# A change to a kernel

A Trainium2 kernel in raw Bass. Each change is traced through the code before it is run; then its result is given, and at the end why.

## The inputs

The reference program's inputs, by name, type and shape:

~~~text
x: float32 [32, 64, 512]
ctx_1024: float32 [32, 64, 128]
g_xattn: float32 [1]
g_ffn: float32 [1]
L0_xattn_Wq: float32 [64, 64]
L0_xattn_Wk: float32 [64, 64]
L0_xattn_Wv: float32 [64, 64]
L0_xattn_Wskip: float32 [64, 64]
L0_ffn_up: float32 [16, 32, 128]
L0_ffn_down: float32 [16, 128, 32]
L0_ffn_perm: int32 [512]
~~~

## The kernel

This version passes the check below.

~~~python
from contextlib import ExitStack
import concourse.bass as bass
from concourse import mybir
from concourse.alu_op_type import AluOpType as ALU
ACT = mybir.ActivationFunctionType
AX = mybir.AxisListType
F32 = mybir.dt.float32
F32R = mybir.dt.float32r
I32 = mybir.dt.int32
U32 = mybir.dt.uint32
EPS = 1e-5
def build_block(nc, x_head, x_rest, ctx, perm, gates, wq, wk, wv_t, wskip_t, up, down, out):
    P = 128
    N, HEAD_ROWS = x_head.shape
    ROWS = HEAD_ROWS + x_rest.shape[1]
    M = ctx.shape[1]
    C = wq.shape[0]
    HEADS, DH, MH = up.shape
    NT = N // P
    PAIRS = ROWS // P
    CH = 512
    CHUNKS = ROWS // CH
    PPC = CH // P
    HPT = P // DH
    UNIT = 2 * 2 * M
    SCALE = 1.0 / float(C) ** 0.5
    es = ExitStack()
    def sb(name, shape, dt=F32):
        return es.enter_context(nc.sbuf_tensor(name, shape, dt))
    def sem(name):
        return es.enter_context(nc.semaphore(name))
    with es:
        xt = sb("xt", [P, NT, ROWS])
        x_rows = sb("x_rows", [P, PAIRS, N])
        stack = sb("stack", [P, 2 * NT, ROWS], F32R)
        x_stage = [sb(f"x_stage{s}", [P, NT, P]) for s in range(2)]
        ctx_stage = [sb(f"ctx_stage{s}", [P, M]) for s in range(2)]
        xn = [sb(f"xn{s}", [P, N]) for s in range(2)]
        x1 = [sb(f"x1_{s}", [P, N]) for s in range(2)]
        xn2 = [sb(f"xn2_{s}", [P, N]) for s in range(2)]
        kq = [sb(f"kq{s}", [P, 2, M]) for s in range(2)]
        vt = [sb(f"vt{s}", [P, 2, C]) for s in range(2)]
        probs = [sb(f"probs{h}", [P, 4, M]) for h in range(2)]
        pn = [[sb(f"pn{s}_{h}", [P, 4, M]) for h in range(2)] for s in range(2)]
        probs_t = [sb(f"probs_t{s}", [P, 2, NT, P]) for s in range(2)]
        high = [sb(f"high{s}", [P, NT, P], F32R) for s in range(2)]
        low = [sb(f"low{s}", [P, NT, P], F32R) for s in range(2)]
        neg_max = [sb(f"neg_max{h}", [P, 4]) for h in range(2)]
        sums = [sb(f"sums{h}", [P, 4]) for h in range(2)]
        inv_sum = [sb(f"inv_sum{h}", [P, 4]) for h in range(2)]
        bn1 = sb("bn1", [P, 6])
        bn2 = sb("bn2", [P, 6])
        stats1 = [sb(f"stats1_{s}", [P, 2]) for s in range(2)]
        stats2 = [sb(f"stats2_{s}", [P, 2]) for s in range(2)]
        var1 = sb("var1", [P, 1])
        var2 = sb("var2", [P, 1])
        rstd1 = [sb(f"rstd1_{s}", [P, 1]) for s in range(2)]
        rstd2 = [sb(f"rstd2_{s}", [P, 1]) for s in range(2)]
        minus_half = sb("minus_half", [P, 1])
        eps = sb("eps", [P, 1])
        ident = sb("ident", [P, P])
        perm_sb = sb("perm_sb", [P, NT], I32)
        out_index = sb("out_index", [P, CHUNKS, NT], I32)
        gates_sb = sb("gates_sb", [P, 2])
        tanh_g = sb("tanh_g", [P, 2])
        wq_sb = sb("wq_sb", [C, C])
        wk_sb = sb("wk_sb", [C, 2, C])
        wkq = sb("wkq", [P, 2, C])
        wv_raw = sb("wv_raw", [P, 2, C])
        wv_sb = sb("wv_sb", [P, 2 * C])
        ws_raw = sb("ws_raw", [P, 2, C])
        ws_sb = sb("ws_sb", [P, 2 * C])
        up_raw = sb("up_raw", [P, HEADS, MH])
        up_high = sb("up_high", [P, HEADS, MH], F32R)
        up_low = sb("up_low", [P, HEADS, MH], F32R)
        down_sb = sb("down_sb", [P, HEADS, DH])
        x_flat = x_rows[:, :, :].rearrange("p a n -> p (a n)")
        hidden = [x_flat[:, g * CH:(g + 1) * CH] for g in range(2 * HPT)]
        result = [x_flat[:, (2 * HPT + g) * CH:(2 * HPT + g + 1) * CH] for g in range(4)]
        bank = [es.enter_context(nc.psum_tensor(f"bank{b}", [P, 512], F32)) for b in range(8)]
        score_bank = bank[0:2]
        probs_t_bank = bank[2:4]
        x1_bank, x_bank, mix_bank, x1t_bank = bank[4:8]
        up_bank = bank[0:4]
        down_bank = [x1_bank, x_bank]
        s_perm = sem("perm_loaded")
        s_wkq = sem("wkq_loaded")
        s_gates = sem("gates_loaded")
        s_wvs = sem("wv_wskip_loaded")
        s_up = sem("up_loaded")
        s_down = sem("down_loaded")
        s_zero = sem("dve_zeroed")
        s_ident = sem("identity_made")
        s_half = sem("constants_set")
        s_index = sem("index_made")
        s_tanh = sem("tanh_made")
        s_wkq_mm = sem("wkq_multiplied")
        s_wkq_sb = sem("wkq_ready")
        s_wvs_sb = sem("wv_wskip_ready")
        s_up_high = sem("up_high_ready")
        s_up_low = sem("up_low_ready")
        s_down_sb = sem("down_ready")
        s_head = sem("x_head_gathered")
        s_rest = sem("x_rest_gathered")
        s_xstage = [sem(f"x_staged{s}") for s in range(2)]
        s_cstage = [sem(f"ctx_staged{s}") for s in range(2)]
        s_t0 = sem("x_transposed")
        s_xevac = sem("x_rows_stored")
        s_bn1a = sem("bn1_done")
        s_st1 = sem("stats1_done")
        s_var1 = sem("var1_done")
        s_rstd1 = sem("rstd1_done")
        s_xn = sem("xn_ready")
        s_kqv = sem("kq_v_multiplied")
        s_kqv_sb = sem("kq_v_stored")
        s_score = sem("scores_ready")
        s_max = sem("max_ready")
        s_exp = sem("exp_done")
        s_inv = sem("inv_sum_ready")
        s_pn = sem("probs_normalised")
        s_pt = sem("probs_transposed")
        s_pt_sb = [sem(f"probs_t_stored{h}") for h in range(2)]
        s_att = sem("attention_done")
        s_x1 = sem("x1_ready")
        s_bn2a = sem("bn2_done")
        s_st2 = sem("stats2_done")
        s_var2 = sem("var2_done")
        s_rstd2 = sem("rstd2_ready")
        s_xn2 = sem("xn2_ready")
        s_x1t = sem("x1_transposed")
        s_x1t_sb = sem("x1_t_stored")
        s_xn2t = sem("xn2_transposed")
        s_high = sem("high_ready")
        s_low = sem("low_ready")
        s_stack = [sem(f"stacked{s}") for s in range(2)]
        s_upmm = sem("up_multiplied")
        s_gelu = sem("gelu_done")
        s_downmm = sem("down_multiplied")
        s_res = sem("result_ready")
        s_out = [sem(f"result_stored{g}") for g in range(4)]
        block = es.enter_context(nc.Block())
        def pipeline(engine, step):
            for i in range(-1, 4):
                step(i, i % 2)
            with engine.Fori(2, PAIRS // 2 - 1) as k:
                for s in range(2):
                    step(2 * k + s, s)
            for i in range(PAIRS - 2, PAIRS + 2):
                step(i, i % 2)
        def has(q):
            return not isinstance(q, int) or 0 <= q < PAIRS
        def past(q, least):
            return not isinstance(q, int) or q >= least
        def pair_rows(q):
            return bass.ds(q * P, P)
        def staged(q, s):
            return 8 * (q - s) + 16
        def store_probs_t(engine, copy, q, s, h):
            if has(q):
                engine.wait_ge(s_pt, 2 * q + h + 1)
                if past(q, 2):
                    engine.wait_ge(s_att, q - 1)
                copy(probs_t[s][:, :, 2 * h:2 * h + 2, :].rearrange("m b t n -> m b (t n)"),
                     probs_t_bank[h][:, :].rearrange("m (b n) -> m b n", b=2)).then_inc(s_pt_sb[h], 1)
        @block.sync
        def _(sp):
            sp.dma_start(perm_sb[:, :], perm).then_inc(s_perm, 16)
            sp.dma_start(wq_sb[:, :], wq).then_inc(s_wkq, 16)
            sp.dma_start(gates_sb[:, :], gates.to_broadcast([P, 2])).then_inc(s_gates, 16)
            def stage(q, s):
                if has(q):
                    if past(q, 2):
                        sp.wait_ge(s_t0, q - 1)
                    sp.wait_ge(s_head if isinstance(q, int) and q < PPC else s_rest, 16 * NT)
                    sp.dma_start(x_stage[s][:, :, :], xt[:, :, pair_rows(q)]).then_inc(s_xstage[s], 16)
                    if past(q, 2):
                        sp.wait_ge(s_kqv, q - 1)
                    sp.dma_start(ctx_stage[s][:, :], ctx[pair_rows(q), :]).then_inc(s_cstage[s], 16)
            def step(i, s):
                if isinstance(i, int) and i == -1:
                    stage(0, 0)
                    for b in range(2):
                        half = slice(b * C, (b + 1) * C)
                        sp.dma_start(wv_raw[half, b, :], wv_t).then_inc(s_wvs, 16)
                        sp.dma_start(ws_raw[half, b, :], wskip_t).then_inc(s_wvs, 16)
                    stage(1, 1)
                    sp.wait_ge(s_zero, 1)
                    for b in range(2):
                        for r in range(2):
                            rows = slice(b * 2 * DH + r * DH, b * 2 * DH + (r + 1) * DH)
                            sp.dma_start(up_raw[rows, r::2, :], up[r::2, :, :].rearrange("h d m -> d h m"))\
                              .then_inc(s_up, 16)
                    sp.dma_start(down_sb[:, :, :], down.rearrange("h m d -> m h d")).then_inc(s_down, 16)
                    return
                stage(i + 2, s)
                if has(i - 2):
                    q = i - 2
                    sp.wait_ge(s_low, q + 1)
                    lo, hi = slice(0, 2 * DH), slice(2 * DH, P)
                    for dst, src, first in ((lo, (high, lo), 0), (hi, (low, lo), 0),
                                            (lo, (high, hi), 1), (hi, (low, hi), 1)):
                        part, rows = src
                        sp.dma_start(stack[dst, first::2, pair_rows(q)].bitcast(F32), part[s][rows, :, :].bitcast(F32))\
                          .then_inc(s_stack[s], 16)
            pipeline(sp, step)
        @block.gpsimd
        def _(pool):
            pool.wait_ge(s_perm, 16)
            for t in range(NT):
                pool.indirect_dma_start(
                    xt[:, t, 0:HEAD_ROWS], None, x_head,
                    bass.IndirectOffsetOnAxis(ap=perm_sb[:, t:t + 1].bitcast(U32), axis=0)).then_inc(s_head, 16)
            pool.memset(ident[:, :], 0.0).then_inc(s_ident, 1)
            pool.memset(minus_half[:, :], -0.5).then_inc(s_half, 1)
            pool.memset(eps[:, :], EPS).then_inc(s_half, 1)
            pool.wait_ge(s_ident, 1)
            pool.affine_select(out=ident[:, :], in_=ident[:, :], compare_op=ALU.not_equal, fill=1.0,
                               base=0, pattern=[[-1, P]], channel_multiplier=1).then_inc(s_ident, 1)
            for t in range(NT):
                pool.indirect_dma_start(
                    xt[:, t, HEAD_ROWS:ROWS], None, x_rest,
                    bass.IndirectOffsetOnAxis(ap=perm_sb[:, t:t + 1].bitcast(U32), axis=0)).then_inc(s_rest, 16)
            pool.wait_ge(s_half, 2)
            def rstd(var, stats, to, done_var, done, q):
                pool.tensor_tensor(var[:, :], stats[:, 1:2], eps[:, :], ALU.add).then_inc(done_var, 1)
                pool.wait_ge(done_var, q + 1)
                pool.tensor_tensor(to[:, :], var[:, :], minus_half[:, :], ALU.pow).then_inc(done, 1)
            def normalise(q, s, h):
                if has(q):
                    pool.wait_ge(s_inv, 2 * q + h + 1)
                    if past(q, 2):
                        pool.wait_ge(s_pt, 2 * q + h - 3)
                    pool.tensor_tensor(pn[s][h][:, :, :], probs[h][:, :, :],
                                       inv_sum[h][:, :].unsqueeze(2).to_broadcast([P, 4, M]),
                                       ALU.mult).then_inc(s_pn, 1)
            def step(i, s):
                normalise(i, s, 0)
                if has(i + 1):
                    q, o = i + 1, 1 - s
                    pool.wait_ge(s_st1, q + 1)
                    rstd(var1, stats1[o], rstd1[o], s_var1, s_rstd1, q)
                normalise(i, s, 1)
                if has(i - 1):
                    q, o = i - 1, 1 - s
                    pool.wait_ge(s_st2, q + 1)
                    if past(q, 2):
                        pool.wait_ge(s_xn2t, q - 1)
                    rstd(var2, stats2[o], rstd2[o], s_var2, s_rstd2, q)
                    pool.wait_ge(s_half, 2)
                    pool.wait_ge(s_rstd2, q + 1)
                    pool.tensor_scalar(xn2[o][:, :], x1[o][:, :], stats2[o][:, 0:1], rstd2[o][:, 0:1],
                                       ALU.subtract, ALU.mult).then_inc(s_xn2, 1)
            pipeline(pool, step)
            pool.wait_ge(s_index, CHUNKS)
            for c in range(CHUNKS):
                for t in range(NT):
                    tile = c * NT + t
                    pool.wait_ge(s_res, tile + 1)
                    pool.indirect_dma_start(
                        out, bass.IndirectOffsetOnAxis(ap=out_index[:, c, t:t + 1].bitcast(U32), axis=0),
                        result[tile % 4], None).then_inc(s_out[tile % 4], 16)
            for g in range(4):
                pool.wait_ge(s_out[g], 16 * CHUNKS * NT // 4)
        @block.tensor
        def _(pe):
            pe.wait_ge(s_ident, 2)
            pe.wait_ge(s_wkq, 48)
            pe.matmul(mix_bank[:, 0:C], wk_sb[:, :, :].rearrange("o b c -> o (b c)"), wq_sb[:, :],
                      start=True, stop=True).then_inc(s_wkq_mm, 1)
            def transposes(to, of, cols=P):
                for t in range(NT):
                    last = pe.transpose(to[:, t * P:(t + 1) * P], of(t), ident[:, :])
                return last
            def scores(q, s, h):
                if has(q):
                    if h == 0:
                        pe.wait_ge(s_xn, q + 1)
                        pe.wait_ge(s_kqv_sb, q + 1)
                    if past(q, 1):
                        pe.wait_ge(s_exp, 2 * q + h - 1)
                    for j in range(2):
                        t = 2 * h + j
                        last = pe.matmul(score_bank[h][:, j * 2 * M:(j + 1) * 2 * M], xn[s][:, t * P:(t + 1) * P],
                                         kq[s][:, :, :].rearrange("c b m -> c (b m)"), start=True, stop=True)
                    last.then_inc(s_score, 1)
            def probs_transposes(q, s, h):
                if has(q):
                    pe.wait_ge(s_pn, 2 * q + h + 1)
                    if past(q, 1):
                        pe.wait_ge(s_pt_sb[h], q)
                    for j in range(2):
                        for b in range(2):
                            at = (2 * b + j) * P
                            last = pe.transpose(probs_t_bank[h][:, at:at + P], pn[s][h][:, 2 * j + b, :], ident[:, :])
                    last.then_inc(s_pt, 1)
            def step(i, s):
                o = 1 - s
                scores(i, s, 0)
                probs_transposes(i - 1, o, 0)
                probs_transposes(i - 1, o, 1)
                if has(i + 1):
                    q = i + 1
                    pe.wait_ge(s_xstage[o], staged(q, o))
                    if past(q, 1):
                        pe.wait_ge(s_xevac, q)
                    transposes(x_bank, lambda t: x_stage[o][:, t, :]).then_inc(s_t0, 1)
                scores(i, s, 1)
                if has(i - 1):
                    q = i - 1
                    if past(q, 1):
                        pe.wait_ge(s_x1, q)
                    if not past(q, 1):
                        pe.wait_ge(s_wvs_sb, 2)
                    pe.matmul(x1_bank[:, :], ws_sb[:, :], xn[o][:, :], start=True, stop=False, skip_group_check=True)
                    pe.wait_ge(s_pt_sb[0], q + 1)
                    pe.wait_ge(s_pt_sb[1], q + 1)
                    for b in range(2):
                        last = pe.matmul(x1_bank[b * C:(b + 1) * C, :], vt[o][:, b, :],
                                         probs_t[o][:, b, :, :].rearrange("m t n -> m (t n)"),
                                         start=False, stop=True, skip_group_check=True)
                    last.then_inc(s_att, 1)
                if has(i + 1):
                    q = i + 1
                    pe.wait_ge(s_cstage[o], staged(q, o))
                    if past(q, 4):
                        pe.wait_ge(s_low, q - 3)
                    if not past(q, 1):
                        pe.wait_ge(s_wkq_sb, 2)
                        pe.wait_ge(s_wvs_sb, 2)
                    pe.matmul(mix_bank[:, 0:M], wkq[:, :, :].rearrange("c b e -> c (b e)"), ctx_stage[o][:, :],
                              start=True, stop=True)
                    pe.matmul(mix_bank[:, M:M + 2 * C], ctx_stage[o][:, :], wv_sb[:, :],
                              start=True, stop=True).then_inc(s_kqv, 1)
                if has(i - 2):
                    q = i - 2
                    pe.wait_ge(s_x1, q + 1)
                    if past(q, 1):
                        pe.wait_ge(s_x1t_sb, q)
                    transposes(x1t_bank, lambda t: x1[s][:, t * P:(t + 1) * P]).then_inc(s_x1t, 1)
                    pe.wait_ge(s_xn2, q + 1)
                    if has(q + 3):
                        pe.wait_ge(s_kqv_sb, q + 4)
                    else:
                        pe.wait_ge(s_low, q)
                    transposes(mix_bank, lambda t: xn2[s][:, t * P:(t + 1) * P]).then_inc(s_xn2t, 1)
            pipeline(pe, step)
            def up_tile(c, t):
                for h in range(t * HPT, (t + 1) * HPT):
                    if not isinstance(c, int) or c > 0 or h >= 4:
                        pe.wait_ge(s_gelu, c * HEADS + h - 3)
                    part = 2 * t + (h % HPT) // 2
                    for w, first in ((up_high, True), (up_low, False)):
                        last = pe.matmul(up_bank[h % 4][:, :], w[:, h, :], stack[:, part, bass.ds(c * CH, CH)],
                                         start=first, stop=not first)
                    last.then_inc(s_upmm, 1)
            def down_tile(c, t):
                pe.wait_ge(s_gelu, c * HEADS + (t + 1) * HPT)
                if not isinstance(c, int) or c > 0 or t >= 2:
                    pe.wait_ge(s_res, c * NT + t - 1)
                for g in range(HPT):
                    h = t * HPT + g
                    last = pe.matmul(down_bank[t % 2][g * DH:(g + 1) * DH, :], down_sb[:, h, :], hidden[h % (2 * HPT)],
                                     start=True, stop=True, skip_group_check=True)
                last.then_inc(s_downmm, 1)
            def chunk(c, last):
                for t in range(NT):
                    if t + 1 < NT:
                        up_tile(c, t + 1)
                    elif not last:
                        stacked(c + 1)
                        up_tile(c + 1, 0)
                    down_tile(c, t)
            def stacked(c):
                for s in range(2):
                    pe.wait_ge(s_stack[s], (c + 1) * (PPC // 2 * 4 * 16))
            pe.wait_ge(s_exp, 2 * PAIRS)
            pe.wait_ge(s_pt_sb[0], PAIRS)
            pe.wait_ge(s_pt_sb[1], PAIRS)
            pe.wait_ge(s_up_high, 1)
            pe.wait_ge(s_up_low, 1)
            stacked(0)
            up_tile(0, 0)
            pe.wait_ge(s_x1, PAIRS)
            pe.wait_ge(s_xevac, PAIRS)
            pe.wait_ge(s_down_sb, 1)
            chunk(0, False)
            with pe.Fori(1, CHUNKS - 1) as c:
                chunk(c, False)
            chunk(CHUNKS - 1, True)
        @block.scalar
        def _(act):
            for b in range(2):
                act.dma_start(wk_sb[:, b, :], wk).then_inc(s_wkq, 16)
            act.wait_ge(s_gates, 16)
            act.activation(tanh_g[:, :], gates_sb[:, :], ACT.Tanh).then_inc(s_tanh, 1)
            act.wait_ge(s_wkq_mm, 1)
            act.activation(wkq[0:C, 0, :], mix_bank[0:C, 0:C], ACT.Copy, scale=SCALE).then_inc(s_wkq_sb, 1)
            act.activation(wkq[C:P, 1, :], mix_bank[C:P, 0:C], ACT.Copy, scale=SCALE).then_inc(s_wkq_sb, 1)
            def exps(q, h):
                if has(q):
                    act.wait_ge(s_max, 2 * q + h + 1)
                    if past(q, 1):
                        act.wait_ge(s_pn, 2 * q + h - 1)
                    for g in range(4):
                        last = act.activation(probs[h][:, g, :], score_bank[h][:, g * M:(g + 1) * M], ACT.Exp,
                                              bias=neg_max[h][:, g:g + 1], accum_out=sums[h][:, g:g + 1])
                    last.then_inc(s_exp, 1)
            def step(i, s):
                o = 1 - s
                if has(i + 1):
                    act.wait_ge(s_t0, i + 2)
                    act.activation(x_rows[:, bass.ds(i + 1, 1), :],
                                   x_bank[:, :].rearrange("p (a n) -> p a n", a=1), ACT.Copy).then_inc(s_xevac, 1)
                exps(i, 0)
                store_probs_t(act, act.copy, i - 1, o, 1)
                if has(i + 1):
                    q = i + 1
                    act.wait_ge(s_kqv, q + 1)
                    if past(q, 2):
                        act.wait_ge(s_score, 2 * q - 2)
                        act.wait_ge(s_att, q - 1)
                    if not past(q, 1):
                        act.wait_ge(s_zero, 1)
                    for b in range(2):
                        half = slice(b * C, (b + 1) * C)
                        act.activation(kq[o][half, b, :], mix_bank[half, 0:M], ACT.Copy)
                    act.activation(vt[o][:, :, :].rearrange("m b c -> m (b c)"), mix_bank[:, M:M + 2 * C], ACT.Copy)\
                       .then_inc(s_kqv_sb, 1)
                exps(i, 1)
                if isinstance(i, int) and i == -1:
                    act.wait_ge(s_up, 64)
                    act.activation(up_high[:, :, :], up_raw[:, :, :], ACT.Copy).then_inc(s_up_high, 1)
                if has(i - 2):
                    q = i - 2
                    act.wait_ge(s_x1t, q + 1)
                    act.activation(xt[:, :, pair_rows(q)], x1t_bank[:, :].rearrange("p (t r) -> p t r", t=NT),
                                   ACT.Copy).then_inc(s_x1t_sb, 1)
                    act.wait_ge(s_xn2t, q + 1)
                    if past(q, 2):
                        act.wait_ge(s_stack[s], 32 * (q - s))
                    act.activation(high[s][:, :, :], mix_bank[:, :].rearrange("p (t r) -> p t r", t=NT),
                                   ACT.Copy).then_inc(s_high, 1)
            pipeline(act, step)
            act.wait_ge(s_x1, PAIRS)
            def gelus(c):
                for h in range(HEADS):
                    act.wait_ge(s_upmm, c * HEADS + h + 1)
                    if not isinstance(c, int) or h >= 2 * HPT:
                        act.wait_ge(s_downmm, c * NT + h // HPT - 1)
                    act.activation(hidden[h % (2 * HPT)], up_bank[h % 4][:, :], ACT.Gelu).then_inc(s_gelu, 1)
            gelus(0)
            with act.Fori(1, CHUNKS) as c:
                gelus(c)
        @block.vector
        def _(dve):
            dve.memset(kq[0][0:C, 1, :], 0.0)
            dve.memset(kq[0][C:P, 0, :], 0.0)
            dve.memset(kq[1][0:C, 1, :], 0.0)
            dve.memset(kq[1][C:P, 0, :], 0.0)
            for w in (wkq, wv_raw, ws_raw):
                dve.memset(w[0:C, 1, :], 0.0)
                dve.memset(w[C:P, 0, :], 0.0)
            dve.memset(up_raw[:, :, :], 0.0).then_inc(s_zero, 1)
            dve.wait_ge(s_zero, 1)
            dve.wait_ge(s_tanh, 1)
            dve.wait_ge(s_wvs, 64)
            for to, w in ((wv_sb, wv_raw), (ws_sb, ws_raw)):
                dve.tensor_scalar(to[:, :], w[:, :, :].rearrange("p b c -> p (b c)"), tanh_g[:, 0:1], None, ALU.mult)\
                   .then_inc(s_wvs_sb, 1)
            def maxima(q, h):
                if has(q):
                    dve.wait_ge(s_score, 2 * q + h + 1)
                    dve.tensor_reduce(neg_max[h][:, :], score_bank[h][:, :].rearrange("n (g m) -> n g m", g=4),
                                      AX.X, ALU.max, negate=True).then_inc(s_max, 1)
            def inverses(q, h):
                if has(q):
                    dve.wait_ge(s_exp, 2 * q + h + 1)
                    dve.reciprocal(inv_sum[h][:, :], sums[h][:, :]).then_inc(s_inv, 1)
            def moments(bn, stats, x, done_bn, done, q):
                dve.bn_stats(bn[:, :], x).then_inc(done_bn, 1)
                dve.wait_ge(s_zero, 1)
                dve.wait_ge(done_bn, q + 1)
                dve.bn_aggr(stats[:, :], bn[:, :]).then_inc(done, 1)
            def step(i, s):
                o = 1 - s
                maxima(i, 0)
                store_probs_t(dve, dve.tensor_copy, i - 1, o, 0)
                if has(i + 1):
                    q = i + 1
                    dve.wait_ge(s_xevac, q + 1)
                    if past(q, 2):
                        dve.wait_ge(s_xn, q - 1)
                    moments(bn1, stats1[o], x_rows[:, bass.ds(q, 1), :], s_bn1a, s_st1, q)
                inverses(i, 0)
                maxima(i, 1)
                if has(i + 1):
                    q = i + 1
                    dve.wait_ge(s_rstd1, q + 1)
                    if past(q, 2):
                        dve.wait_ge(s_att, q - 1)
                    dve.tensor_scalar(xn[o][:, :].rearrange("p (a n) -> p a n", a=1), x_rows[:, bass.ds(q, 1), :],
                                      stats1[o][:, 0:1], rstd1[o][:, 0:1], ALU.subtract, ALU.mult).then_inc(s_xn, 1)
                if has(i - 1):
                    q = i - 1
                    dve.wait_ge(s_att, q + 1)
                    if past(q, 2):
                        dve.wait_ge(s_x1t, q - 1)
                        dve.wait_ge(s_xn2, q - 1)
                    dve.tensor_tensor(x1[o][:, :].rearrange("p (a n) -> p a n", a=1), x_rows[:, bass.ds(q, 1), :],
                                      x1_bank[:, :].rearrange("p (a n) -> p a n", a=1), ALU.add).then_inc(s_x1, 1)
                    dve.wait_ge(s_x1, q + 1)
                    moments(bn2, stats2[o], x1[o][:, :], s_bn2a, s_st2, q)
                inverses(i, 1)
                if has(i - 2):
                    q = i - 2
                    dve.wait_ge(s_high, q + 1)
                    dve.tensor_tensor(low[s][:, :, :], mix_bank[:, :].rearrange("p (t r) -> p t r", t=NT),
                                      high[s][:, :, :].bitcast(F32), ALU.subtract).then_inc(s_low, 1)
                if isinstance(i, int) and i == -1:
                    dve.wait_ge(s_up_high, 1)
                    dve.tensor_tensor(up_low[:, :, :], up_raw[:, :, :], up_high[:, :, :].bitcast(F32), ALU.subtract)\
                       .then_inc(s_up_low, 1)
                    dve.wait_ge(s_down, 16)
                    dve.tensor_scalar(down_sb[:, :, :], down_sb[:, :, :], tanh_g[:, 1:2], None, ALU.mult)\
                       .then_inc(s_down_sb, 1)
                    for c in range(CHUNKS):
                        dve.tensor_scalar(out_index[:, c, :], perm_sb[:, :], float(c * N), None, ALU.add)\
                           .then_inc(s_index, 1)
            pipeline(dve, step)
            def results(c):
                for t in range(NT):
                    tile = c * NT + t
                    dve.wait_ge(s_downmm, tile + 1)
                    if not isinstance(c, int):
                        dve.wait_ge(s_out[t % 4], 16 * c)
                    dve.tensor_tensor(result[t % 4].rearrange("p (a r) -> p a r", a=1),
                                      down_bank[t % 2][:, :].rearrange("p (a r) -> p a r", a=1),
                                      xt[:, t:t + 1, bass.ds(c * CH, CH)], ALU.add).then_inc(s_res, 1)
            dve.wait_ge(s_x1t_sb, PAIRS)
            results(0)
            with dve.Fori(1, CHUNKS) as c:
                results(c)
def kernel(x, ctx_1024, g_xattn, g_ffn, L0_xattn_Wq, L0_xattn_Wk, L0_xattn_Wv, L0_xattn_Wskip,
           L0_ffn_up, L0_ffn_down, L0_ffn_perm):
    import numpy as np
    from concourse import bacc
    from concourse.bass_utils import run_bass_kernel_spmd
    batches, channels, n = x.shape
    rows = batches * channels
    head = 512
    xt = np.asarray(x).reshape(rows, n).T
    ins = {
        "x_head": xt[:, :head],
        "x_rest": xt[:, head:],
        "ctx": np.asarray(ctx_1024).reshape(rows, -1),
        "perm": np.asarray(L0_ffn_perm).astype(np.int32).reshape(n // 128, 128).T,
        "gates": np.concatenate([np.asarray(g_xattn), np.asarray(g_ffn)]).reshape(1, 2),
        "wq": L0_xattn_Wq,
        "wk": L0_xattn_Wk,
        "wv_t": np.asarray(L0_xattn_Wv).T,
        "wskip_t": np.asarray(L0_xattn_Wskip).T,
        "up": L0_ffn_up,
        "down": L0_ffn_down,
    }
    nc = bacc.Bacc("TRN2", target_bir_lowering=False, num_devices=1)
    arrays, args = {}, {}
    for name, a in ins.items():
        a = np.ascontiguousarray(a)
        arrays[f"in_{name}"] = a
        args[name] = nc.dram_tensor(f"in_{name}", a.shape, mybir.dt.from_np(a.dtype), kind="ExternalInput").ap()
    chunk = 512
    out = nc.dram_tensor("out_0", (rows // chunk * n, chunk), F32, kind="ExternalOutput").ap()
    build_block(nc, out=out, **args)
    r = run_bass_kernel_spmd(nc, [arrays], core_ids=[0])
    y = r.results[0]["out_0"].reshape(rows // chunk, n, chunk)
    return np.ascontiguousarray(y.transpose(0, 2, 1)).reshape(batches, channels, n)
~~~

## The check

Each version is built for the chip and then run in the instruction-level simulator with its race detector on. The run must end, and the outputs must be finite and agree with the reference within bounds. A version can fail by a data race, a semaphore race, a deadlock, NaN or inf, wrong values, a read of memory that it has not written, or a refusal by the build. The simulator fills memory that was never written with NaN and refuses most reads of bytes that still belong to an earlier tile. The race detector takes semaphore waits and drains, with what follows from them, as order. Queue order serves between TensorE's matmuls and transposes, except in the row-tile case below; on another engine it does not order a compute instruction's write after an earlier compute instruction's read, whatever the distance. It also counts as data races, when nothing orders them, two engines on one PSUM bank and 32-partition quadrant, reads included; two matmuls from different row tiles of one tiling mode into one bank and quadrant; and two Pool instructions in which different Q7 cores both read or both write the same 16 partitions, the cores being counted from each operand's start partition. A wait on an engine's compute instruction covers its earlier compute instructions. Most reads of SBUF or PSUM bytes last written under another tensor's name are refused, padding included.

## Change 1, to the kernel above

~~~diff
--- before.py
+++ after.py
@@ -23,6 +23,7 @@
     PPC = CH // P
     HPT = P // DH
     UNIT = 2 * 2 * M
+    UNSTAGED = 5
     SCALE = 1.0 / float(C) ** 0.5
     es = ExitStack()
     def sb(name, shape, dt=F32):
@@ -55,9 +56,11 @@
         var1 = sb("var1", [P, 1])
         var2 = sb("var2", [P, 1])
         rstd1 = [sb(f"rstd1_{s}", [P, 1]) for s in range(2)]
-        rstd2 = [sb(f"rstd2_{s}", [P, 1]) for s in range(2)]
+        rstd2 = sb("rstd2", [P, 1])
         minus_half = sb("minus_half", [P, 1])
+        minus_one = sb("minus_one", [P, 1])
         eps = sb("eps", [P, 1])
+        neg_mean2 = sb("neg_mean2", [P, 1])
         ident = sb("ident", [P, P])
         perm_sb = sb("perm_sb", [P, NT], I32)
         out_index = sb("out_index", [P, CHUNKS, NT], I32)
@@ -80,7 +83,7 @@
         bank = [es.enter_context(nc.psum_tensor(f"bank{b}", [P, 512], F32)) for b in range(8)]
         score_bank = bank[0:2]
         probs_t_bank = bank[2:4]
-        x1_bank, x_bank, mix_bank, x1t_bank = bank[4:8]
+        x1_bank, x_bank, kqv_bank, xn2_bank = bank[4:8]
         up_bank = bank[0:4]
         down_bank = [x1_bank, x_bank]
         s_perm = sem("perm_loaded")
@@ -125,6 +128,7 @@
         s_bn2a = sem("bn2_done")
         s_st2 = sem("stats2_done")
         s_var2 = sem("var2_done")
+        s_neg = sem("neg_mean2_ready")
         s_rstd2 = sem("rstd2_ready")
         s_xn2 = sem("xn2_ready")
         s_x1t = sem("x1_transposed")
@@ -145,7 +149,7 @@
             with engine.Fori(2, PAIRS // 2 - 1) as k:
                 for s in range(2):
                     step(2 * k + s, s)
-            for i in range(PAIRS - 2, PAIRS + 2):
+            for i in range(PAIRS - 2, PAIRS + 3):
                 step(i, i % 2)
         def has(q):
             return not isinstance(q, int) or 0 <= q < PAIRS
@@ -153,8 +157,8 @@
             return not isinstance(q, int) or q >= least
         def pair_rows(q):
             return bass.ds(q * P, P)
-        def staged(q, s):
-            return 8 * (q - s) + 16
+        def staged(q, s, first=0):
+            return 8 * (q - s - first) + 16
         def store_probs_t(engine, copy, q, s, h):
             if has(q):
                 engine.wait_ge(s_pt, 2 * q + h + 1)
@@ -169,10 +173,11 @@
             sp.dma_start(gates_sb[:, :], gates.to_broadcast([P, 2])).then_inc(s_gates, 16)
             def stage(q, s):
                 if has(q):
-                    if past(q, 2):
-                        sp.wait_ge(s_t0, q - 1)
-                    sp.wait_ge(s_head if isinstance(q, int) and q < PPC else s_rest, 16 * NT)
-                    sp.dma_start(x_stage[s][:, :, :], xt[:, :, pair_rows(q)]).then_inc(s_xstage[s], 16)
+                    if past(q, UNSTAGED):
+                        if past(q, UNSTAGED + 2):
+                            sp.wait_ge(s_t0, q - 1)
+                        sp.wait_ge(s_rest, 16 * NT)
+                        sp.dma_start(x_stage[s][:, :, :], xt[:, :, pair_rows(q)]).then_inc(s_xstage[s], 16)
                     if past(q, 2):
                         sp.wait_ge(s_kqv, q - 1)
                     sp.dma_start(ctx_stage[s][:, :], ctx[pair_rows(q), :]).then_inc(s_cstage[s], 16)
@@ -193,34 +198,35 @@
                     sp.dma_start(down_sb[:, :, :], down.rearrange("h m d -> m h d")).then_inc(s_down, 16)
                     return
                 stage(i + 2, s)
-                if has(i - 2):
-                    q = i - 2
+                if has(i - 3):
+                    q = i - 3
                     sp.wait_ge(s_low, q + 1)
                     lo, hi = slice(0, 2 * DH), slice(2 * DH, P)
                     for dst, src, first in ((lo, (high, lo), 0), (hi, (low, lo), 0),
                                             (lo, (high, hi), 1), (hi, (low, hi), 1)):
                         part, rows = src
-                        sp.dma_start(stack[dst, first::2, pair_rows(q)].bitcast(F32), part[s][rows, :, :].bitcast(F32))\
-                          .then_inc(s_stack[s], 16)
+                        sp.dma_start(stack[dst, first::2, pair_rows(q)].bitcast(F32),
+                                     part[1 - s][rows, :, :].bitcast(F32)).then_inc(s_stack[1 - s], 16)
             pipeline(sp, step)
         @block.gpsimd
         def _(pool):
+            pool.memset(ident[:, :], 0.0).then_inc(s_ident, 1)
+            pool.memset(minus_half[:, :], -0.5).then_inc(s_half, 1)
+            pool.memset(minus_one[:, :], -1.0).then_inc(s_half, 1)
+            pool.memset(eps[:, :], EPS).then_inc(s_half, 1)
+            pool.wait_ge(s_ident, 1)
+            pool.affine_select(out=ident[:, :], in_=ident[:, :], compare_op=ALU.not_equal, fill=1.0,
+                               base=0, pattern=[[-1, P]], channel_multiplier=1).then_inc(s_ident, 1)
             pool.wait_ge(s_perm, 16)
             for t in range(NT):
                 pool.indirect_dma_start(
                     xt[:, t, 0:HEAD_ROWS], None, x_head,
                     bass.IndirectOffsetOnAxis(ap=perm_sb[:, t:t + 1].bitcast(U32), axis=0)).then_inc(s_head, 16)
-            pool.memset(ident[:, :], 0.0).then_inc(s_ident, 1)
-            pool.memset(minus_half[:, :], -0.5).then_inc(s_half, 1)
-            pool.memset(eps[:, :], EPS).then_inc(s_half, 1)
-            pool.wait_ge(s_ident, 1)
-            pool.affine_select(out=ident[:, :], in_=ident[:, :], compare_op=ALU.not_equal, fill=1.0,
-                               base=0, pattern=[[-1, P]], channel_multiplier=1).then_inc(s_ident, 1)
             for t in range(NT):
                 pool.indirect_dma_start(
                     xt[:, t, HEAD_ROWS:ROWS], None, x_rest,
                     bass.IndirectOffsetOnAxis(ap=perm_sb[:, t:t + 1].bitcast(U32), axis=0)).then_inc(s_rest, 16)
-            pool.wait_ge(s_half, 2)
+            pool.wait_ge(s_half, 3)
             def rstd(var, stats, to, done_var, done, q):
                 pool.tensor_tensor(var[:, :], stats[:, 1:2], eps[:, :], ALU.add).then_inc(done_var, 1)
                 pool.wait_ge(done_var, q + 1)
@@ -234,22 +240,24 @@
                                        inv_sum[h][:, :].unsqueeze(2).to_broadcast([P, 4, M]),
                                        ALU.mult).then_inc(s_pn, 1)
             def step(i, s):
-                normalise(i, s, 0)
+                if has(i - 2):
+                    q = i - 2
+                    pool.wait_ge(s_st2, q + 1)
+                    if past(q, 2):
+                        pool.wait_ge(s_xn2t, q - 1)
+                    pool.tensor_tensor(neg_mean2[:, :], stats2[s][:, 0:1], minus_one[:, :], ALU.mult).then_inc(s_neg, 1)
+                    rstd(var2, stats2[s], rstd2, s_var2, s_rstd2, q)
+                    pool.wait_ge(s_half, 3)
+                    pool.wait_ge(s_rstd2, q + 1)
+                    pool.wait_ge(s_neg, q + 1)
+                    pool.tensor_scalar(xn2[s][:, :], x1[s][:, :], neg_mean2[:, 0:1], rstd2[:, 0:1],
+                                       ALU.add, ALU.mult).then_inc(s_xn2, 1)
                 if has(i + 1):
                     q, o = i + 1, 1 - s
                     pool.wait_ge(s_st1, q + 1)
                     rstd(var1, stats1[o], rstd1[o], s_var1, s_rstd1, q)
+                normalise(i, s, 0)
                 normalise(i, s, 1)
-                if has(i - 1):
-                    q, o = i - 1, 1 - s
-                    pool.wait_ge(s_st2, q + 1)
-                    if past(q, 2):
-                        pool.wait_ge(s_xn2t, q - 1)
-                    rstd(var2, stats2[o], rstd2[o], s_var2, s_rstd2, q)
-                    pool.wait_ge(s_half, 2)
-                    pool.wait_ge(s_rstd2, q + 1)
-                    pool.tensor_scalar(xn2[o][:, :], x1[o][:, :], stats2[o][:, 0:1], rstd2[o][:, 0:1],
-                                       ALU.subtract, ALU.mult).then_inc(s_xn2, 1)
             pipeline(pool, step)
             pool.wait_ge(s_index, CHUNKS)
             for c in range(CHUNKS):
@@ -265,7 +273,7 @@
         def _(pe):
             pe.wait_ge(s_ident, 2)
             pe.wait_ge(s_wkq, 48)
-            pe.matmul(mix_bank[:, 0:C], wk_sb[:, :, :].rearrange("o b c -> o (b c)"), wq_sb[:, :],
+            pe.matmul(kqv_bank[:, 0:C], wk_sb[:, :, :].rearrange("o b c -> o (b c)"), wq_sb[:, :],
                       start=True, stop=True).then_inc(s_wkq_mm, 1)
             def transposes(to, of, cols=P):
                 for t in range(NT):
@@ -296,21 +304,45 @@
             def step(i, s):
                 o = 1 - s
                 scores(i, s, 0)
+                if has(i + 1):
+                    q = i + 1
+                    if past(q, 4):
+                        pe.wait_ge(s_x1t_sb, q - 3)
+                    elif past(q, 1):
+                        pe.wait_ge(s_xevac, q)
+                    if past(q, UNSTAGED):
+                        pe.wait_ge(s_xstage[o], staged(q, 1 - o, UNSTAGED))
+                        transposes(x_bank, lambda t: x_stage[o][:, t, :]).then_inc(s_t0, 1)
+                    else:
+                        pe.wait_ge(s_head if q < PPC else s_rest, 16 * NT)
+                        transposes(x_bank, lambda t: xt[:, t, q * P:(q + 1) * P]).then_inc(s_t0, 1)
                 probs_transposes(i - 1, o, 0)
                 probs_transposes(i - 1, o, 1)
+                scores(i, s, 1)
+                if has(i - 2):
+                    q = i - 2
+                    pe.wait_ge(s_x1, q + 1)
+                    if has(q + 3):
+                        pe.wait_ge(s_xevac, q + 4)
+                    else:
+                        pe.wait_ge(s_x1t_sb, q)
+                    transposes(x_bank, lambda t: x1[s][:, t * P:(t + 1) * P]).then_inc(s_x1t, 1)
                 if has(i + 1):
                     q = i + 1
-                    pe.wait_ge(s_xstage[o], staged(q, o))
+                    pe.wait_ge(s_cstage[o], staged(q, o))
                     if past(q, 1):
-                        pe.wait_ge(s_xevac, q)
-                    transposes(x_bank, lambda t: x_stage[o][:, t, :]).then_inc(s_t0, 1)
-                scores(i, s, 1)
+                        pe.wait_ge(s_kqv_sb, q)
+                    else:
+                        pe.wait_ge(s_wkq_sb, 2)
+                        pe.wait_ge(s_wvs_sb, 2)
+                    pe.matmul(kqv_bank[:, 0:M], wkq[:, :, :].rearrange("c b e -> c (b e)"), ctx_stage[o][:, :],
+                              start=True, stop=True)
+                    pe.matmul(kqv_bank[:, M:M + 2 * C], ctx_stage[o][:, :], wv_sb[:, :],
+                              start=True, stop=True).then_inc(s_kqv, 1)
                 if has(i - 1):
                     q = i - 1
                     if past(q, 1):
                         pe.wait_ge(s_x1, q)
-                    if not past(q, 1):
-                        pe.wait_ge(s_wvs_sb, 2)
                     pe.matmul(x1_bank[:, :], ws_sb[:, :], xn[o][:, :], start=True, stop=False, skip_group_check=True)
                     pe.wait_ge(s_pt_sb[0], q + 1)
                     pe.wait_ge(s_pt_sb[1], q + 1)
@@ -319,30 +351,12 @@
                                          probs_t[o][:, b, :, :].rearrange("m t n -> m (t n)"),
                                          start=False, stop=True, skip_group_check=True)
                     last.then_inc(s_att, 1)
-                if has(i + 1):
-                    q = i + 1
-                    pe.wait_ge(s_cstage[o], staged(q, o))
-                    if past(q, 4):
-                        pe.wait_ge(s_low, q - 3)
-                    if not past(q, 1):
-                        pe.wait_ge(s_wkq_sb, 2)
-                        pe.wait_ge(s_wvs_sb, 2)
-                    pe.matmul(mix_bank[:, 0:M], wkq[:, :, :].rearrange("c b e -> c (b e)"), ctx_stage[o][:, :],
-                              start=True, stop=True)
-                    pe.matmul(mix_bank[:, M:M + 2 * C], ctx_stage[o][:, :], wv_sb[:, :],
-                              start=True, stop=True).then_inc(s_kqv, 1)
                 if has(i - 2):
                     q = i - 2
-                    pe.wait_ge(s_x1, q + 1)
+                    pe.wait_ge(s_xn2, q + 1)
                     if past(q, 1):
-                        pe.wait_ge(s_x1t_sb, q)
-                    transposes(x1t_bank, lambda t: x1[s][:, t * P:(t + 1) * P]).then_inc(s_x1t, 1)
-                    pe.wait_ge(s_xn2, q + 1)
-                    if has(q + 3):
-                        pe.wait_ge(s_kqv_sb, q + 4)
-                    else:
                         pe.wait_ge(s_low, q)
-                    transposes(mix_bank, lambda t: xn2[s][:, t * P:(t + 1) * P]).then_inc(s_xn2t, 1)
+                    transposes(xn2_bank, lambda t: xn2[s][:, t * P:(t + 1) * P]).then_inc(s_xn2t, 1)
             pipeline(pe, step)
             def up_tile(c, t):
                 for h in range(t * HPT, (t + 1) * HPT):
@@ -381,7 +395,7 @@
             stacked(0)
             up_tile(0, 0)
             pe.wait_ge(s_x1, PAIRS)
-            pe.wait_ge(s_xevac, PAIRS)
+            pe.wait_ge(s_x1t_sb, PAIRS)
             pe.wait_ge(s_down_sb, 1)
             chunk(0, False)
             with pe.Fori(1, CHUNKS - 1) as c:
@@ -394,8 +408,8 @@
             act.wait_ge(s_gates, 16)
             act.activation(tanh_g[:, :], gates_sb[:, :], ACT.Tanh).then_inc(s_tanh, 1)
             act.wait_ge(s_wkq_mm, 1)
-            act.activation(wkq[0:C, 0, :], mix_bank[0:C, 0:C], ACT.Copy, scale=SCALE).then_inc(s_wkq_sb, 1)
-            act.activation(wkq[C:P, 1, :], mix_bank[C:P, 0:C], ACT.Copy, scale=SCALE).then_inc(s_wkq_sb, 1)
+            act.activation(wkq[0:C, 0, :], kqv_bank[0:C, 0:C], ACT.Copy, scale=SCALE).then_inc(s_wkq_sb, 1)
+            act.activation(wkq[C:P, 1, :], kqv_bank[C:P, 0:C], ACT.Copy, scale=SCALE).then_inc(s_wkq_sb, 1)
             def exps(q, h):
                 if has(q):
                     act.wait_ge(s_max, 2 * q + h + 1)
@@ -413,6 +427,12 @@
                                    x_bank[:, :].rearrange("p (a n) -> p a n", a=1), ACT.Copy).then_inc(s_xevac, 1)
                 exps(i, 0)
                 store_probs_t(act, act.copy, i - 1, o, 1)
+                exps(i, 1)
+                if has(i - 2):
+                    q = i - 2
+                    act.wait_ge(s_x1t, q + 1)
+                    act.activation(xt[:, :, pair_rows(q)], x_bank[:, :].rearrange("p (t r) -> p t r", t=NT),
+                                   ACT.Copy).then_inc(s_x1t_sb, 1)
                 if has(i + 1):
                     q = i + 1
                     act.wait_ge(s_kqv, q + 1)
@@ -423,22 +443,18 @@
                         act.wait_ge(s_zero, 1)
                     for b in range(2):
                         half = slice(b * C, (b + 1) * C)
-                        act.activation(kq[o][half, b, :], mix_bank[half, 0:M], ACT.Copy)
-                    act.activation(vt[o][:, :, :].rearrange("m b c -> m (b c)"), mix_bank[:, M:M + 2 * C], ACT.Copy)\
+                        act.activation(kq[o][half, b, :], kqv_bank[half, 0:M], ACT.Copy)
+                    act.activation(vt[o][:, :, :].rearrange("m b c -> m (b c)"), kqv_bank[:, M:M + 2 * C], ACT.Copy)\
                        .then_inc(s_kqv_sb, 1)
-                exps(i, 1)
-                if isinstance(i, int) and i == -1:
+                if isinstance(i, int) and i == 0:
                     act.wait_ge(s_up, 64)
                     act.activation(up_high[:, :, :], up_raw[:, :, :], ACT.Copy).then_inc(s_up_high, 1)
                 if has(i - 2):
                     q = i - 2
-                    act.wait_ge(s_x1t, q + 1)
-                    act.activation(xt[:, :, pair_rows(q)], x1t_bank[:, :].rearrange("p (t r) -> p t r", t=NT),
-                                   ACT.Copy).then_inc(s_x1t_sb, 1)
                     act.wait_ge(s_xn2t, q + 1)
                     if past(q, 2):
                         act.wait_ge(s_stack[s], 32 * (q - s))
-                    act.activation(high[s][:, :, :], mix_bank[:, :].rearrange("p (t r) -> p t r", t=NT),
+                    act.activation(high[s][:, :, :], xn2_bank[:, :].rearrange("p (t r) -> p t r", t=NT),
                                    ACT.Copy).then_inc(s_high, 1)
             pipeline(act, step)
             act.wait_ge(s_x1, PAIRS)
@@ -484,15 +500,22 @@
             def step(i, s):
                 o = 1 - s
                 maxima(i, 0)
+                if has(i - 2):
+                    moments(bn2, stats2[s], x1[s][:, :], s_bn2a, s_st2, i - 2)
                 store_probs_t(dve, dve.tensor_copy, i - 1, o, 0)
+                if has(i - 3):
+                    q = i - 3
+                    dve.wait_ge(s_high, q + 1)
+                    dve.tensor_tensor(low[o][:, :, :], xn2_bank[:, :].rearrange("p (t r) -> p t r", t=NT),
+                                      high[o][:, :, :].bitcast(F32), ALU.subtract).then_inc(s_low, 1)
                 if has(i + 1):
                     q = i + 1
                     dve.wait_ge(s_xevac, q + 1)
                     if past(q, 2):
                         dve.wait_ge(s_xn, q - 1)
                     moments(bn1, stats1[o], x_rows[:, bass.ds(q, 1), :], s_bn1a, s_st1, q)
+                maxima(i, 1)
                 inverses(i, 0)
-                maxima(i, 1)
                 if has(i + 1):
                     q = i + 1
                     dve.wait_ge(s_rstd1, q + 1)
@@ -500,6 +523,7 @@
                         dve.wait_ge(s_att, q - 1)
                     dve.tensor_scalar(xn[o][:, :].rearrange("p (a n) -> p a n", a=1), x_rows[:, bass.ds(q, 1), :],
                                       stats1[o][:, 0:1], rstd1[o][:, 0:1], ALU.subtract, ALU.mult).then_inc(s_xn, 1)
+                inverses(i, 1)
                 if has(i - 1):
                     q = i - 1
                     dve.wait_ge(s_att, q + 1)
@@ -508,15 +532,7 @@
                         dve.wait_ge(s_xn2, q - 1)
                     dve.tensor_tensor(x1[o][:, :].rearrange("p (a n) -> p a n", a=1), x_rows[:, bass.ds(q, 1), :],
                                       x1_bank[:, :].rearrange("p (a n) -> p a n", a=1), ALU.add).then_inc(s_x1, 1)
-                    dve.wait_ge(s_x1, q + 1)
-                    moments(bn2, stats2[o], x1[o][:, :], s_bn2a, s_st2, q)
-                inverses(i, 1)
-                if has(i - 2):
-                    q = i - 2
-                    dve.wait_ge(s_high, q + 1)
-                    dve.tensor_tensor(low[s][:, :, :], mix_bank[:, :].rearrange("p (t r) -> p t r", t=NT),
-                                      high[s][:, :, :].bitcast(F32), ALU.subtract).then_inc(s_low, 1)
-                if isinstance(i, int) and i == -1:
+                if isinstance(i, int) and i == 0:
                     dve.wait_ge(s_up_high, 1)
                     dve.tensor_tensor(up_low[:, :, :], up_raw[:, :, :], up_high[:, :, :].bitcast(F32), ALU.subtract)\
                        .then_inc(s_up_low, 1)
~~~

### Trace

1. Hunks in order.
 - `UNSTAGED = 5`.
 - `rstd2` becomes one buffer; `minus_one` and `neg_mean2` are added.
 - Banks 6 and 7 become `kqv_bank` and `xn2_bank`; `x_bank` (bank 5) now also takes the x1 transposes.
 - `s_neg` is added, the pipeline gains step PAIRS+2, and `staged` gains `first`.
 - SP stages x only from pair 5 and stacks pair i-3 from `[1 - s]`.
 - Pool sets its constants first, then gathers. Its step runs xn2(i-2), rstd1(i+1), then both normalises.
 - PE order is scores0, x transposes (i+1), probs transposes, scores1, x1t(i-2), kqv(i+1), att(i-1), xn2t(i-2).
 - ACT evacuates x1t from `x_bank` before kqv; `up_high` moves to step 0.
 - DVE runs `moments(bn2, ...)` for pair i-2 near the start of the step and low(i-3). It loses `dve.wait_ge(s_x1, q + 1)`, and the `up_low` work moves to step 0.

2. Shapes: N=512, NT=4, M=128, C=64, PPC=4. Static steps are -1..3, the loop covers 4..PAIRS-3, and the tail is PAIRS-2..PAIRS+2. The first symbolic step, 4, gives i-3=1 and i+1=5, so `has` and `past(q, UNSTAGED)` hold as true.

3. Staging. SP at i=3 stages q=5 in slot 1 with no s_t0 wait, a first use. q=6 in the loop waits s_t0>=5, which pair 4 supplies. q=7 waits s_t0>=6, so pair 5 has been read. PE's thresholds are 8*(5-0-5)+16=16 for q=5, 8*(6-1-5)+16=16 for q=6 and 32 for q=7. These match one 16-count DMA per use. Pairs 0..3 read `xt` after s_head>=64, and pair 4 after s_rest>=64. ACT overwrites `xt` pair q only after s_x1t>=q+1, later on PE than the read of pair q.

4. Bank 5. Step i writes x(i+1) after s_x1t_sb>=q-3=i-2, which is x1t(i-3), the previous occupant. For q=1..3 the previous occupant is x(q-1), closed by s_xevac>=q. x1t(i-2) waits s_xevac>=i+2, the evacuation of pair i+1. In the tail, i=PAIRS-1 waits s_x1t_sb>=PAIRS-3. The down matmuls wait s_x1t_sb>=PAIRS. The bank is guarded throughout.

5. Banks 6 and 7. kqv(q) waits s_kqv_sb>=q, or for q=0 s_wkq_sb>=2 and s_wvs_sb>=2. The latter also covers the removed wait before `ws_sb`. xn2t(q) waits s_low>=q, and low(q-1) follows high(q-1), so both readers of bank 7 are done.

6. Stacking. SP at step i handles q=i-3, whose parity is 1-s, matching `part[1 - s]`. ACT's high(q) waits s_stack[s]>=32*(q-s). For q=2 that is 64, the four DMAs of pair 0, issued at SP step 3. ACT needs it at step 4. low(q) follows high(q), so `low` reuse is covered too.

7. Could the new orders deadlock? At step i, DVE's xn(i+1) needs s_att>=i. PE's att(i-1) needs s_x1>=i-1 from DVE step i-1, and both probs stores, which precede it on DVE and ACT. Pool's xn2(i-2) needs s_st2>=i-1, made on DVE before st1(i+1). exp(i,1) needs max(i,1), now ahead of both inverses. PE's xn2t(i-2) needs low(i-3), which needs high(i-3) from ACT step i-1. No cycle appears.

8. The moved moments: who orders the read of `x1`? Pair i-2 is written at the end of DVE step i-1 by `dve.tensor_tensor(x1[o]...).then_inc(s_x1, 1)`. At step i, `moments(bn2, stats2[s], x1[s][:, :], ...)` starts with `dve.bn_stats(bn[:, :], x)`. Its waits on s_zero and done_bn come after bn_stats, so they do not protect this read.

9. Can maxima(i,0)'s wait stand in? It asks s_score>=2i+1. PE's scores(i,0) waits s_xn>=i+1, s_kqv_sb>=i+1 and s_exp>=2i-1. In DVE step i-1, xn(i) comes before x1(i-2), and exp(i-1,0) rests on still earlier DVE work. PE step i-1 waited s_x1>=i-2 at most, pair i-3. The first wait for pair i-2, s_x1>=i-1, stands at x1t in PE step i, after scores(i,0). At i=2, s_score>=5 can therefore be reached without s_x1>=1. The intervening reduction adds distance only.

10. The tail removes even that distance. At i=PAIRS, `maxima(i, 0)` is empty. DVE's last instruction at PAIRS-1 writes `x1` for pair PAIRS-2, and the next one is bn_stats reading it, with no wait between. The Trainium skill's VectorE page says that the drain after an operation does not make a same-engine read-after-write safe, and that the compiler treats one as needing a semaphore. This pair of accesses is unordered on every schedule.

11. Is `bn2` itself reused safely? At step PAIRS-1, bn_aggr(PAIRS-3) precedes maxima(PAIRS-1,1). exp(PAIRS-1,1) waits that s_max, and DVE's inverse waits that exp. The aggregate is complete before the next bn_stats, so this one closes.

12. `neg_mean2` and single `rstd2`: in the middle, DVE waits s_rstd1>=i+1 in step i-1. Pool makes that increment after xn2(i-3), and st2(i-2) then carries the order back to Pool. At Pool step PAIRS there is no rstd1(PAIRS) before it. s_st2>=PAIRS-1 comes from DVE, which has waited s_xn2 only to PAIRS-3. s_xn2t>=PAIRS-3 reaches only pair PAIRS-4. The write of `neg_mean2` is therefore not ordered after the read of it by `tensor_scalar` for pair PAIRS-3. Pool queue order does not count for a write after a read. This is a second gap, later than the first.

13. New operands: `neg_mean2` and `rstd2` are [P,1] SBUF scalars of one dtype; s_neg>=q+1 and s_rstd2>=q+1 precede their use, and s_half>=3 covers `minus_one`. `ALU.add` of the negated mean keeps the arithmetic. `up_high` and `up_low` at step 0 keep their s_up and s_up_high waits, and the final PE waits remain.

14. Weighing: banks, counts and progress hold. The removed s_x1 wait leaves bn_stats reading `x1` unordered, first at step 2 and without any intervening DVE instruction in the tail. The `neg_mean2` reuse comes later. The forecast is a data race.

Verdict before the run: it fails with a data race (chance of passing: 6 in 100).

### Result

The version failed with a data race.

~~~text
RaceCondition: Single-core race (core 0)
READ(x1_0) without proper synchronization with prior op WRITE(x1_0) which is DVE instruction #38, but this READ is only synchronized with DVE instructions through #36.
Prior Instruction I-1784 : DVE TensorTensor wait:S[attention_done]>=1 out=[dt.float32@x1_0_set:[[512, 128], [1, 512]]] in=[dt.float32@x_rows_set:[[8192, 128], [1, 512]], dt.float32@bank4_set:[[512, 128], [1, 512]]] op=AluOpType.add  update:S[x1_ready]++1
Current Instruction I-1787 : DVE BNStats out=[dt.float32@bn2_set:[[6, 128], [1, 6]]] in=[dt.float32@x1_0_set:[[512, 128], [1, 512]]]  update:S[bn2_done]++1
~~~

## Trying a fix

Steps 8 and 9 found this: write I-1784 (DVE #38) fills `x1_0` for pair 0, and BNStats I-1787 reads it while ordered only through #36. A repair needs s_x1 before bn_stats. Step 12's `neg_mean2` gap, shared by `rstd2`, needs a Pool wait on s_xn2.

~~~diff
--- before.py
+++ after.py
@@ -246,4 +246,6 @@
                     if past(q, 2):
                         pool.wait_ge(s_xn2t, q - 1)
+                    if past(q, 1):
+                        pool.wait_ge(s_xn2, q)
                     pool.tensor_tensor(neg_mean2[:, :], stats2[s][:, 0:1], minus_one[:, :], ALU.mult).then_inc(s_neg, 1)
                     rstd(var2, stats2[s], rstd2, s_var2, s_rstd2, q)
@@ -502,4 +504,5 @@
                 maxima(i, 0)
                 if has(i - 2):
+                    dve.wait_ge(s_x1, i - 1)
                     moments(bn2, stats2[s], x1[s][:, :], s_bn2a, s_st2, i - 2)
                 store_probs_t(dve, dve.tensor_copy, i - 1, o, 0)
~~~

Pair i-2 brings s_x1 to i-1, so the new DVE wait covers its write and the earlier bn_aggr. On Pool, s_xn2 at q means that pair q-1 has read `neg_mean2` and `rstd2`. Both waits look at earlier increments of their own engine, so neither can deadlock, and no tile or semaphore is added. The bank, stack and staging counts recount correctly; a hidden order fault elsewhere in this large reordering remains the main risk. Chance of passing: 88 in 100.

The patched version passed the check.

The pass confirms that both waits end without a deadlock and leave no reported race. It does not test the Pool hunk alone, and the patched version was not run on a chip. The patch cures the fault and keeps the change's single buffers and moved moments. "shared by `rstd2`" is false: the pow that writes `rstd2` already waits `s_var2>=q+1`, which covers the earlier `tensor_scalar`. No further place to mend shows.

## Why change 1 failed

The deciding rule is the checker's: a DVE read of what DVE wrote needs a wait or a drain, directly or through another engine, that covers the write. Before the change, `dve.wait_ge(s_x1, q + 1)` stood after the `x1` write and before `moments(bn2, ...)`, and covered it.

On a chip the harm is unclear. The VectorE page says the drain does not make a same-engine read-after-write safe, yet one intervening DVE operation removed the staleness it measured, and `maxima` is such an operation here. At step PAIRS none intervenes (not run), and the page measured neither `bn_stats` nor this full-tile access.

The trace in hindsight. The forecast was right, and by the reported cause. Steps 8 and 9 decided it, and they hold. The message confirms step 9 at pair 0.

No run reported step 10's tail case. Step 12's second fault was not reported either, but it follows from the code for `neg_mean2`; `rstd2` was covered by its `s_var2` wait. The patched version lacks that fault: `s_xn2>=q` covers the read for pair q-1. Its pass also agrees with step 7, which found no deadlock, in the simulator.

To carry over. When a change moves a DVE read of an SBUF tile to a later pipeline step and drops its wait, check that the waits or drains left before the read, with what follows from them, cover the write itself. In this kernel `s_score` reached only an earlier DVE instruction.
